# Bidirectional WKV conditioning, RWKV token/channel mixing, and a 32-expert routed feed-forward

A Trainium2 kernel in Tile, and a series of changes to it. Each change is traced through the code, then its result is given.

The kernel keeps four batch activations `xs[b]` in SBUF and handles them one batch at a time. The generator `wkv` runs two forward and two backward scans per channel chunk on VectorE, and `together` advances it step by step beside `mixes` (layernorms, time mix and channel mix) and later beside `token_mlps` (routing, shared MLP and latent projection). The expert loop then takes 32 experts in turn: TensorE writes two-bank `ps` tiles, ScalarE applies Relu and Square, VectorE scales by the routing weights and accumulates into `yl[b]`. Weights reuse the slots of `wpool`, scan temporaries live in `cpool`, and the expert tiles live in `epool`, opened after `apool` and `bpool` have closed. The framework orders all accesses by data dependencies, and a slot passes to the next tile of its tag once every accessor of the earlier tile is done.

## The inputs

The reference program's inputs, by name, type and shape:

~~~text
x: float32 [4, 512, 512]
fside_BxSxS_0: float32 [4, 512, 512]
cond_512: float32 [4, 128]
L0_cond_w: float32 [512]
L0_cond_u: float32 [512]
L0_attn_ln1_g: float32 [512]
L0_attn_ln1_b: float32 [512]
L0_attn_ln2_g: float32 [512]
L0_attn_ln2_b: float32 [512]
L0_attn_tm_w: float32 [512]
L0_attn_tm_u: float32 [512]
L0_attn_tm_mu_r: float32 [512]
L0_attn_tm_mu_k: float32 [512]
L0_attn_tm_mu_v: float32 [512]
L0_attn_tm_Wr: float32 [512, 512]
L0_attn_tm_Wk: float32 [512, 512]
L0_attn_tm_Wv: float32 [512, 512]
L0_attn_tm_Wout: float32 [512, 512]
L0_attn_cm_mu_r: float32 [512]
L0_attn_cm_mu_k: float32 [512]
L0_attn_cm_Wr: float32 [512, 512]
L0_attn_cm_Wk: float32 [512, 512]
L0_attn_cm_Wv: float32 [512, 512]
L0_cond2_w: float32 [512]
L0_cond2_u: float32 [512]
L0_ffn_gate_w: float32 [32, 512]
L0_ffn_gate_bias: float32 [32]
L0_ffn_fc1_w: float32 [256, 512]
L0_ffn_fc2_w: float32 [512, 256]
L0_ffn_w1: float32 [32, 256, 256]
L0_ffn_w2: float32 [32, 256, 256]
L0_ffn_shared_up_w: float32 [1024, 512]
L0_ffn_shared_down_w: float32 [512, 1024]
~~~

## The kernel

This version passes the check below.

~~~python
import math
from contextlib import ExitStack
import concourse.bass as bass
import concourse.tile as tile
from concourse import mybir
from concourse._compat import with_exitstack
from concourse.masks import make_identity
F32 = mybir.dt.float32
AF = mybir.ActivationFunctionType
ALU = mybir.AluOpType
AX = mybir.AxisListType
P = 128
B = 4
T = 512
C = 512
NC = C // P
E = 32
G = 4
EG = E // G
NT = T // P
BIG = 3.0e38
VECS = [
    "L0_cond_w", "L0_cond_u", "L0_cond2_w", "L0_cond2_u",
    "L0_attn_ln1_g", "L0_attn_ln1_b", "L0_attn_ln2_g", "L0_attn_ln2_b", "L0_attn_tm_u",
    "L0_attn_tm_mu_r", "L0_attn_tm_mu_k", "L0_attn_tm_mu_v", "L0_attn_cm_mu_r", "L0_attn_cm_mu_k",
]
@with_exitstack
def model_kernel(ctx: ExitStack, tc: tile.TileContext, a: dict, out: bass.AP):
    nc = tc.nc
    const = ctx.enter_context(tc.tile_pool(name="const", bufs=1))
    keep = ctx.enter_context(tc.tile_pool(name="keep", bufs=1))
    wpool = ctx.enter_context(tc.tile_pool(name="wpool", bufs=1))
    psum = ctx.enter_context(tc.tile_pool(name="psum", bufs=4, space=bass.MemoryType.PSUM))
    dram = ctx.enter_context(tc.tile_pool(name="dram", bufs=1, space=bass.MemoryType.DRAM))
    def acc_tile():
        return psum.tile([P, 2, T], F32, tag="ps", name="ps")
    def product(dst, lhs, rhs, n):
        for k in range(n):
            nc.tensor.matmul(dst, lhsT=lhs(k), rhs=rhs(k), start=(k == 0), stop=(k == n - 1))
    vec = const.tile([P, len(VECS) * NC], F32, tag="vec", name="vec")
    nc.sync.dma_start(vec, a["vecs"])
    temb = const.tile([P, B, P], F32, tag="temb", name="temb")
    nc.sync.dma_start(
        temb.rearrange("p b d -> p (b d)"),
        a["cond"].rearrange("(o b) d -> o (b d)", o=1).to_broadcast([P, B * P]),
    )
    def col(name, c):
        i = VECS.index(name) * NC + c
        return vec[:, i : i + 1]
    xs = [keep.tile([P, NC, T], F32, tag=f"x{b}", name=f"x{b}") for b in range(B)]
    nc.sync.dma_start(xs[0], a["x"][0].rearrange("c p t -> p c t"))
    tsum = const.tile([P, B], F32, tag="tsum", name="tsum")
    nc.vector.tensor_reduce(tsum, temb, axis=AX.X, op=ALU.add)
    tf = const.tile([P, B], F32, tag="tf", name="tf")
    nc.scalar.activation(tf, tsum, AF.Sigmoid)
    tf_decay = const.tile([P, B], F32, tag="tf_decay", name="tf_decay")
    nc.vector.tensor_scalar(tf_decay, tf, 0.5, 0.5, ALU.mult, ALU.add)
    tf_out = const.tile([P, B], F32, tag="tf_out", name="tf_out")
    nc.vector.tensor_scalar(tf_out, tf, 0.2, 0.8, ALU.mult, ALU.add)
    decays = {}
    for cond in ("L0_cond", "L0_cond2"):
        i = VECS.index(cond + "_w") * NC
        ew = const.tile([P, NC], F32, tag=cond + "ew", name="ew")
        nc.scalar.activation(ew, vec[:, i : i + NC], AF.Exp)
        nc.scalar.activation(ew, ew, AF.Exp, scale=-1.0)
        decays[cond] = const.tile([P, B, NC], F32, tag=cond + "decay", name="decay")
        for b in range(B):
            nc.vector.tensor_scalar(decays[cond][:, b, :], ew, tf_decay[:, b : b + 1], None, ALU.mult)
    tm_ub = const.tile([P, NC], F32, tag="tm_ub", name="tm_ub")
    i = VECS.index("L0_attn_tm_u") * NC
    nc.vector.tensor_scalar(tm_ub, vec[:, i : i + NC], math.log(1e8), None, ALU.add)
    eps = const.tile([P, 1], F32, tag="eps", name="eps")
    nc.vector.memset(eps, 1e-5)
    mean_w = const.tile([P, P], F32, tag="mean_w", name="mean_w")
    nc.vector.memset(mean_w, 1.0 / C)
    ident = const.tile([P, P], F32, tag="ident", name="ident")
    make_identity(nc, ident)
    lower = const.tile([P, G, G], F32, tag="lower", name="lower")
    nc.vector.memset(lower, 0.0)
    for g in range(1, G):
        nc.vector.memset(lower[:, g, 0:g], 1.0)
    def load(tag, src, shape):
        t = wpool.tile(shape, F32, tag=tag, name=tag)
        nc.sync.dma_start(t, src)
        return t
    cpool = ctx.enter_context(tc.tile_pool(name="cpool", bufs=1))
    def wkv(b, cond, dst):
        for c in range(NC):
            def tmp(tag, n=T, bufs=1):
                return cpool.tile([P, n], F32, tag=tag, name=tag, bufs=bufs)
            dec = decays[cond][:, b, c : c + 1]
            decb = dec.to_broadcast([P, T])
            k = tmp("k", bufs=2)
            nc.sync.dma_start(k, a["side"][b, c])
            ek = tmp("ek", bufs=2)
            nc.vector.tensor_scalar(ek, k, 30.0, None, ALU.min)
            nc.scalar.activation(ek, ek, AF.Exp)
            euk = tmp("euk", bufs=2)
            nc.vector.tensor_scalar(euk, k, col(cond + "_u", c), 30.0, ALU.add, ALU.min)
            nc.scalar.activation(euk, euk, AF.Exp)
            er = tmp("er")
            nc.scalar.activation(er, xs[b][:, c, :], AF.Exp, scale=-1.0)
            ekv = tmp("ekv", bufs=2)
            nc.gpsimd.tensor_tensor(ekv, ek, k, ALU.mult)
            eukv = tmp("eukv")
            nc.gpsimd.tensor_tensor(eukv, euk, k, ALU.mult)
            yield
            sums = []
            for which, data, own in (("den", ek, euk), ("num", ekv, eukv)):
                back = tmp("back" + which, T + 1)
                nc.gpsimd.memset(back[:, T : T + 1], 0.0)
                nc.vector.tensor_tensor_scan(back[:, T - 1 :: -1], decb, data[:, ::-1], 0.0, ALU.mult, ALU.add)
                s = tmp(which)
                nc.vector.tensor_tensor_scan(s, decb, data, 0.0, ALU.mult, ALU.add)
                nc.vector.scalar_tensor_tensor(s, back[:, 1:], dec, s, ALU.mult, ALU.add)
                nc.vector.tensor_tensor(s, s, own, ALU.add)
                sums.append(s)
                yield
            den, num = sums
            nc.vector.tensor_scalar(den, den, 1e-8, None, ALU.max)
            nc.vector.scalar_tensor_tensor(den, er, 1.0, den, ALU.add, ALU.mult)
            nc.vector.reciprocal(den, den)
            nc.vector.scalar_tensor_tensor(dst[:, c, :], num, tf_out[:, b : b + 1], den, ALU.mult, ALU.mult)
            yield
    def together(main, other):
        for _ in main:
            next(other, None)
        for _ in other:
            pass
    zpool = ctx.enter_context(tc.tile_pool(name="zpool", bufs=2))
    def new_z():
        return zpool.tile([P, NC, T], F32, tag="z", name="z")
    with tc.tile_pool(name="apool", bufs=1) as ap:
        def new(tag, n=NC, bufs=1):
            return ap.tile([P, n, T], F32, tag=tag, name=tag, bufs=bufs)
        def layernorm(src, which):
            ps = acc_tile()
            product(ps[:, 0, :], lambda k: mean_w, lambda k: src[:, k, :], NC)
            xc = new("d")
            sq = new("m", bufs=2)
            for c in range(NC):
                nc.vector.tensor_tensor(xc[:, c, :], src[:, c, :], ps[:, 0, :], ALU.subtract)
                nc.scalar.activation(sq[:, c, :], xc[:, c, :], AF.Square)
            product(ps[:, 1, :], lambda k: mean_w, lambda k: sq[:, k, :], NC)
            rstd = ap.tile([P, T], F32, tag="rstd", name="rstd")
            nc.scalar.activation(rstd, ps[:, 1, :], AF.Sqrt, bias=eps)
            nc.vector.reciprocal(rstd, rstd)
            h = ap.tile([P, NC, T + 1], F32, tag="h", name="h")
            nc.gpsimd.memset(h[:, :, 0:1], 0.0)
            d = xc
            for c in range(NC):
                nc.vector.tensor_tensor(xc[:, c, :], xc[:, c, :], rstd, ALU.mult)
                nc.scalar.activation(
                    h[:, c, 1:], xc[:, c, :], AF.Identity,
                    bias=col(f"L0_attn_{which}_b", c), scale=col(f"L0_attn_{which}_g", c),
                )
            for c in range(NC):
                nc.vector.tensor_tensor(d[:, c, :], h[:, c, 1:], h[:, c, :T], ALU.subtract)
            return h, d
        def mixed(h, d, mu):
            m = new("m", bufs=2)
            for c in range(NC):
                nc.vector.scalar_tensor_tensor(
                    m[:, c, :], d[:, c, :], col(f"L0_attn_{mu}", c), h[:, c, :T], ALU.mult, ALU.add
                )
            return m
        def dense(w, m):
            for j in range(NC // 2):
                ps = acc_tile()
                for k in range(NC):
                    for i in range(2):
                        f = 2 * j + i
                        nc.tensor.matmul(
                            ps[:, i, :], lhsT=w[:, k, f * P : (f + 1) * P], rhs=m[:, k, :],
                            start=(k == 0), stop=(k == NC - 1),
                        )
                yield slice(2 * j, 2 * j + 2), ps
        wa = {}
        def mixes(b, y):
            h, d = layernorm(y, "ln1")
            yield
            mk = mixed(h, d, "tm_mu_k")
            mv = mixed(h, d, "tm_mu_v")
            g = new("g")
            for s, ps in dense(wa["tm_Wk"], mk):
                for i in range(2):
                    c = s.start + i
                    nc.scalar.activation(g[:, c, :], ps[:, i, :], AF.Sigmoid, bias=tm_ub[:, c : c + 1])
                yield
            mr = mixed(h, d, "tm_mu_r")
            for s, ps in dense(wa["tm_Wv"], mv):
                nc.vector.tensor_tensor(g[:, s, :], g[:, s, :], ps, ALU.mult)
                yield
            for s, ps in dense(wa["tm_Wr"], mr):
                r = new("r", 2, bufs=2)
                nc.scalar.activation(r, ps, AF.Sigmoid)
                nc.vector.tensor_tensor(g[:, s, :], g[:, s, :], r, ALU.mult)
                yield
            for s, ps in dense(wa["tm_Wout"], g):
                nc.vector.tensor_tensor(y[:, s, :], y[:, s, :], ps, ALU.add)
            h, d = layernorm(y, "ln2")
            yield
            mk = mixed(h, d, "cm_mu_k")
            mr = mixed(h, d, "cm_mu_r")
            nc.gpsimd.tensor_tensor(xs[b], xs[b], y, ALU.add)
            k2 = new("g")
            for s, ps in dense(wa["cm_Wk"], mk):
                r = new("r", 2, bufs=2)
                nc.scalar.activation(r, ps, AF.Relu)
                nc.scalar.activation(k2[:, s, :], r, AF.Square)
                yield
            gate = list(dense(wa["cm_Wr"], mr))
            yield
            for (s, ps), (_, pr) in zip(dense(wa["cm_Wv"], k2), gate):
                r = new("r", 2, bufs=2)
                nc.scalar.activation(r, pr, AF.Sigmoid)
                nc.vector.tensor_tensor(r, r, ps, ALU.mult)
                nc.gpsimd.tensor_tensor(xs[b][:, s, :], xs[b][:, s, :], r, ALU.add)
                yield
        y = new("y", bufs=2)
        for _ in wkv(0, "L0_cond", y):
            pass
        for n in ("tm_Wk", "tm_Wv", "tm_Wr", "tm_Wout", "cm_Wk", "cm_Wr", "cm_Wv"):
            wa[n] = load(n, a[n], [P, NC, C])
        for b in range(1, B):
            nc.sync.dma_start(xs[b], a["x"][b].rearrange("c p t -> p c t"))
        for b in range(B):
            if b + 1 < B:
                y_next = new("y", bufs=2)
                beside = wkv(b + 1, "L0_cond", y_next)
            else:
                z = new_z()
                beside = wkv(0, "L0_cond2", z)
            together(mixes(b, y), beside)
            y = y_next
    up = [load(t, a["up"][i], [P, NC, 512]) for i, t in enumerate(("tm_Wk", "tm_Wv"))]
    down = [load(t, a["down"][i], [P, 4, C]) for i, t in enumerate(("tm_Wr", "tm_Wout"))]
    fc1 = load("cm_Wk", a["fc1"], [P, NC, 256])
    fc2 = load("cm_Wr", a["fc2"], [P, 2, C])
    gate_w = const.tile([P, NC, E], F32, tag="gate_w", name="gate_w")
    nc.sync.dma_start(gate_w, a["gate_w"])
    gate_b = const.tile([P, E], F32, tag="gate_b", name="gate_b")
    nc.sync.dma_start(gate_b, a["gate_b"].to_broadcast([P, E]))
    late = ctx.enter_context(tc.tile_pool(name="late", bufs=1))
    lat = [late.tile([P, 2, T], F32, tag=f"lat{b}", name=f"lat{b}") for b in range(B)]
    yl = [late.tile([P, 2, T], F32, tag=f"yl{b}", name=f"yl{b}") for b in range(B)]
    cw_dram = dram.tile([E, B, T], F32, tag="cw", name="cw_dram")
    with tc.tile_pool(name="bpool", bufs=1) as bp:
        def small(tag, shape):
            return bp.tile([P, *shape], F32, tag=tag, name=tag)
        def route(b, z):
            ps = acc_tile()
            for t in range(NT):
                product(
                    ps[:, 0, t * E : (t + 1) * E],
                    lambda k: z[:, k, t * P : (t + 1) * P], lambda k: gate_w[:, k, :], NC,
                )
            score = small("score", [NT, E])
            nc.scalar.activation(score.rearrange("p t e -> p (t e)"), ps[:, 0, : NT * E], AF.Sigmoid)
            sb = small("sb", [NT * G, EG])
            nc.vector.tensor_tensor(
                sb.rearrange("p (t g) e -> p t (g e)", t=NT), score,
                gate_b.unsqueeze(1).to_broadcast([P, NT, E]), ALU.add,
            )
            top = small("top", [NT * G, EG])
            for i in range(NT * G):
                nc.vector.max(out=top[:, i, :], in_=sb[:, i, :])
            gs = small("gs", [NT, G])
            nc.vector.tensor_tensor(
                gs.rearrange("p t g -> p (t g)"), top[:, :, 0], top[:, :, 1], ALU.add
            )
            other = gs.unsqueeze(2).to_broadcast([P, NT, G, G])
            own = gs.unsqueeze(3).to_broadcast([P, NT, G, G])
            ahead = small("ahead", [NT, G, G])
            equal = small("equal", [NT, G, G])
            nc.vector.tensor_tensor(ahead, other, own, ALU.is_gt)
            nc.vector.tensor_tensor(equal, other, own, ALU.is_equal)
            nc.vector.tensor_tensor(
                equal, equal, lower.unsqueeze(1).to_broadcast([P, NT, G, G]), ALU.mult
            )
            nc.vector.tensor_tensor(ahead, ahead, equal, ALU.add)
            rank = small("rank", [NT * G])
            nc.vector.tensor_reduce(
                rank, ahead.rearrange("p t g j -> p (t g) j"), axis=AX.X, op=ALU.add
            )
            on = small("on", [NT * G])
            nc.vector.tensor_scalar(on, rank, 2.0, None, ALU.is_lt)
            off = small("off", [NT * G])
            nc.vector.tensor_scalar(off, on, -1.0, BIG, ALU.add, ALU.mult)
            nc.vector.tensor_tensor(sb, sb, on.unsqueeze(2).to_broadcast([P, NT * G, EG]), ALU.mult)
            nc.vector.tensor_tensor(sb, sb, off.unsqueeze(2).to_broadcast([P, NT * G, EG]), ALU.add)
            sbt = sb.rearrange("p (t g) e -> p t (g e)", t=NT)
            top8 = small("top8", [NT, 8])
            left = small("left", [NT, E])
            for t in range(NT):
                nc.vector.max(out=top8[:, t, :], in_=sbt[:, t, :])
                nc.vector.match_replace(
                    out=left[:, t, :], in_to_replace=top8[:, t, :], in_values=sbt[:, t, :],
                    imm_value=-1.1 * BIG,
                )
            cw = bp.tile([P, NT, E], F32, tag="cw", name="cw", bufs=2)
            nc.vector.tensor_tensor(cw, left, sbt, ALU.not_equal)
            nc.vector.tensor_tensor(cw, cw, score, ALU.mult)
            norm = small("norm", [NT])
            nc.vector.tensor_reduce(norm, cw, axis=AX.X, op=ALU.add)
            nc.vector.reciprocal(norm, norm)
            nc.vector.scalar_tensor_tensor(
                cw, cw, 2.5, norm.unsqueeze(2).to_broadcast([P, NT, E]), ALU.mult, ALU.mult
            )
            return cw
        def token_mlps(b, z):
            cw = route(b, z)
            yield
            sh = bp.tile([P, 8, T], F32, tag="sh", name="sh")
            for j in range(4):
                ps = acc_tile()
                for i in range(2):
                    f = 2 * j + i
                    w, o = up[f // 4], (f % 4) * P
                    product(ps[:, i, :], lambda k: w[:, k, o : o + P], lambda k: z[:, k, :], NC)
                r = bp.tile([P, 2, T], F32, tag="r", name="r", bufs=2)
                nc.scalar.activation(r, ps, AF.Relu)
                nc.scalar.activation(sh[:, 2 * j : 2 * j + 2, :], r, AF.Square)
                yield
            ps = acc_tile()
            for i in range(2):
                product(ps[:, i, :], lambda k: fc1[:, k, i * P : (i + 1) * P], lambda k: z[:, k, :], NC)
            nc.scalar.copy(lat[b], ps)
            yield
            ps = acc_tile()
            for t in range(NT):
                nc.tensor.transpose(ps[:E, 0, t * P : (t + 1) * P], cw[:, t, :], ident)
            cwt = bp.tile([E, T], F32, tag="cwt", name="cwt")
            nc.scalar.copy(cwt, ps[:E, 0, :])
            nc.sync.dma_start(cw_dram[:, b, :], cwt)
            for j in range(2):
                ps = acc_tile()
                for i in range(2):
                    o = (2 * j + i) * P
                    product(
                        ps[:, i, :], lambda k: down[k // 4][:, k % 4, o : o + P], lambda k: sh[:, k, :], 8
                    )
                s = slice(2 * j, 2 * j + 2)
                nc.vector.tensor_tensor(xs[b][:, s, :], xs[b][:, s, :], ps, ALU.add)
                yield
        for b in range(B):
            beside, z_next = iter(()), None
            if b + 1 < B:
                z_next = new_z()
                beside = wkv(b + 1, "L0_cond2", z_next)
            together(token_mlps(b, z), beside)
            z = z_next
    room = ("cm_Wv", "tm_Wk", "tm_Wv", "tm_Wr", "tm_Wout")
    with tc.tile_pool(name="epool", bufs=2) as ep:
        def second(e, b, w2, g):
            ps = acc_tile()
            for i in range(2):
                product(ps[:, i, :], lambda k: w2[:, k, i * P : (i + 1) * P], lambda k: g[:, k, :], 2)
            if e == 0:
                nc.vector.tensor_copy(yl[b], ps)
            else:
                nc.vector.tensor_tensor(yl[b], yl[b], ps, ALU.add)
        waiting = []
        for e in range(E):
            if e % 2 == 0:
                w12 = wpool.tile([P, 2, 2, 2, 256], F32, tag=room[(e // 2) % len(room)], name="w12")
                for i in range(2):
                    nc.sync.dma_start(w12[:, i, 0], a["w1"][e + i])
                    nc.sync.dma_start(w12[:, i, 1], a["w2"][e + i])
            w1, w2 = w12[:, e % 2, 0], w12[:, e % 2, 1]
            cwb = ep.tile([P, B, T], F32, tag="cwb", name="cwb")
            nc.sync.dma_start(
                cwb.rearrange("p b t -> p (b t)"),
                cw_dram[e : e + 1].rearrange("e b t -> e (b t)").to_broadcast([P, B * T]),
            )
            for b in range(B):
                ps = acc_tile()
                for i in range(2):
                    product(
                        ps[:, i, :], lambda k: w1[:, k, i * P : (i + 1) * P], lambda k: lat[b][:, k, :], 2
                    )
                g = ep.tile([P, 2, T], F32, tag="g", name="g", bufs=4)
                nc.scalar.activation(g, ps, AF.Relu)
                nc.scalar.activation(g, g, AF.Square)
                nc.vector.tensor_tensor(g, g, cwb[:, b : b + 1, :].to_broadcast([P, 2, T]), ALU.mult)
                waiting.append((e, b, w2, g))
                if len(waiting) > 2:
                    second(*waiting.pop(0))
        for step in waiting:
            second(*step)
        for b in range(B):
            for j in range(2):
                ps = acc_tile()
                for i in range(2):
                    o = (2 * j + i) * P
                    product(ps[:, i, :], lambda k: fc2[:, k, o : o + P], lambda k: yl[b][:, k, :], 2)
                res = ep.tile([P, 2, T], F32, tag="g", name="res", bufs=4)
                nc.vector.tensor_tensor(res, xs[b][:, 2 * j : 2 * j + 2, :], ps, ALU.add)
                nc.sync.dma_start(out[b, 2 * j : 2 * j + 2].rearrange("c p t -> p c t"), res)
def kernel(**inputs):
    import numpy as np
    import concourse.bacc as bacc
    from concourse.bass_utils import run_bass_kernel_spmd
    inp = {k: np.asarray(v) for k, v in inputs.items()}
    def chunks(m, *lead):
        return m.reshape(-1, P, m.shape[-1]).transpose(1, 0, 2)
    arrays = {
        "x": inp["x"].transpose(0, 2, 1).reshape(B, NC, P, T),
        "side": inp["fside_BxSxS_0"].transpose(0, 2, 1).reshape(B, NC, P, T),
        "cond": inp["cond_512"],
        "vecs": np.concatenate([inp[n].reshape(NC, P).T for n in VECS], axis=1),
        "gate_w": chunks(inp["L0_ffn_gate_w"].T),
        "gate_b": inp["L0_ffn_gate_bias"].reshape(1, E),
        "up": np.stack([chunks(m.T) for m in np.split(inp["L0_ffn_shared_up_w"], 2, axis=0)]),
        "down": np.stack([chunks(m.T) for m in np.split(inp["L0_ffn_shared_down_w"], 2, axis=1)]),
        "fc1": chunks(inp["L0_ffn_fc1_w"].T),
        "fc2": chunks(inp["L0_ffn_fc2_w"].T),
        "w1": inp["L0_ffn_w1"].transpose(0, 2, 1).reshape(E, 2, P, 256).transpose(0, 2, 1, 3),
        "w2": inp["L0_ffn_w2"].transpose(0, 2, 1).reshape(E, 2, P, 256).transpose(0, 2, 1, 3),
    }
    for n in ("tm_Wr", "tm_Wk", "tm_Wv", "tm_Wout", "cm_Wr", "cm_Wk", "cm_Wv"):
        arrays[n] = chunks(inp["L0_attn_" + n].T)
    nc = bacc.Bacc("TRN2", target_bir_lowering=False, num_devices=1)
    feed, args = {}, {}
    for n, v in arrays.items():
        feed[f"in_{n}"] = np.ascontiguousarray(v)
        args[n] = nc.dram_tensor(f"in_{n}", v.shape, mybir.dt.from_np(v.dtype), kind="ExternalInput").ap()
    out = nc.dram_tensor("out_0", (B, NC, P, T), F32, kind="ExternalOutput").ap()
    with tile.TileContext(nc) as tc:
        model_kernel(tc, args, out)
    r = run_bass_kernel_spmd(nc, [feed], core_ids=[0])
    got = r.results[0]["out_0"]
    return np.ascontiguousarray(got.reshape(B, C, T).transpose(0, 2, 1))
~~~

## The check

Each version is built for the chip and then run in the instruction-level simulator with its race detector on. The run must end, and the outputs must be finite and agree with the reference within bounds. A version can fail by a data race (a PSUM bank conflict among them), a semaphore race, a deadlock, NaN or inf, wrong values, a read of memory that it has not written, or a refusal by the build. The simulator fills memory that was never written with NaN and refuses most reads of bytes that still belong to an earlier tile. Tile gives a tile its slot at its first write; tiles of one tag take their slots in the order in which the code first writes them, while other ready work may be reordered; a deadlock over slots is found when the kernel is built.

## Change 1, to the kernel above

~~~diff
--- before.py
+++ after.py
@@ -379,9 +379,10 @@
                     product(
                         ps[:, i, :], lambda k: w1[:, k, i * P : (i + 1) * P], lambda k: lat[b][:, k, :], 2
                     )
+                r = ep.tile([P, 2, T], F32, tag="r", name="r", bufs=2)
+                nc.scalar.activation(r, ps, AF.Relu)
                 g = ep.tile([P, 2, T], F32, tag="g", name="g", bufs=4)
-                nc.scalar.activation(g, ps, AF.Relu)
-                nc.scalar.activation(g, g, AF.Square)
+                nc.scalar.activation(g, r, AF.Square)
                 nc.vector.tensor_tensor(g, g, cwb[:, b : b + 1, :].to_broadcast([P, 2, T]), ALU.mult)
                 waiting.append((e, b, w2, g))
                 if len(waiting) > 2:
~~~

In the expert loop the Relu result now goes to a new epool tile r with two buffers, and Square reads r to write g. Two things are to be checked: whether each r slot is rewritten only after the Square that reads it, and whether epool with the added tag r fits in SBUF beside the pools still open.

`nc.scalar.activation(r, ps, AF.Relu)` writes `r`, and `nc.scalar.activation(g, r, AF.Square)` is its only reader, in the same trip. The loops make 32 × 4 = 128 such tiles over two slots. `waiting` carries `g` and never `r`, so when the third `r` is first written, the Square of the first one is already emitted and releases the slot. The first place holds.

The second is a sum of bytes per partition, before any padding. Open beside `epool` are `const` 4244, `keep` 4 × 8192, `wpool` seven tags of 8192, `cpool` 24576 plus two rows of 513 floats (4104), `zpool` 2 × 8192 and `late` eight tiles of 4096. That is 172188. The Trainium skill's page "SBUF — State Buffer" gives 224 KiB less 16 KiB of descriptor scratch, 212992 bytes, so no more than 40804 remain.

`epool` asks for `cwb` 2 × 8192, `g` 4 × 4096 and now `r` 2 × 4096, which is 40960. The pool cannot be placed, and the build stops there.

Verdict: the build refuses it.

Result: the version was refused by the build.

~~~text
ValueError: Not enough space for pool "epool" with 40 kb per partition, max_allocated=0 in MemoryType.SB. There was 39.5 kb per partition left
  Pool allocated at kernel.py:354
  line 431, in kernel: model_kernel(tc, args, out)
~~~

## Change 2, to the kernel above

~~~diff
--- before.py
+++ after.py
@@ -104,7 +104,6 @@
             nc.gpsimd.tensor_tensor(ekv, ek, k, ALU.mult)
             eukv = tmp("eukv")
             nc.gpsimd.tensor_tensor(eukv, euk, k, ALU.mult)
-            yield
             sums = []
             for which, data, own in (("den", ek, euk), ("num", ekv, eukv)):
                 back = tmp("back" + which, T + 1)
@@ -115,7 +114,6 @@
                 nc.vector.scalar_tensor_tensor(s, back[:, 1:], dec, s, ALU.mult, ALU.add)
                 nc.vector.tensor_tensor(s, s, own, ALU.add)
                 sums.append(s)
-                yield
             den, num = sums
             nc.vector.tensor_scalar(den, den, 1e-8, None, ALU.max)
             nc.vector.scalar_tensor_tensor(den, er, 1.0, den, ALU.add, ALU.mult)
@@ -147,7 +145,6 @@
             nc.vector.reciprocal(rstd, rstd)
             h = ap.tile([P, NC, T + 1], F32, tag="h", name="h")
             nc.gpsimd.memset(h[:, :, 0:1], 0.0)
-            d = xc
             for c in range(NC):
                 nc.vector.tensor_tensor(xc[:, c, :], xc[:, c, :], rstd, ALU.mult)
                 nc.scalar.activation(
@@ -155,8 +152,8 @@
                     bias=col(f"L0_attn_{which}_b", c), scale=col(f"L0_attn_{which}_g", c),
                 )
             for c in range(NC):
-                nc.vector.tensor_tensor(d[:, c, :], h[:, c, 1:], h[:, c, :T], ALU.subtract)
-            return h, d
+                nc.vector.tensor_tensor(xc[:, c, :], h[:, c, 1:], h[:, c, :T], ALU.subtract)
+            return h, xc
         def mixed(h, d, mu):
             m = new("m", bufs=2)
             for c in range(NC):
@@ -226,13 +223,14 @@
             nc.sync.dma_start(xs[b], a["x"][b].rearrange("c p t -> p c t"))
         for b in range(B):
             if b + 1 < B:
-                y_next = new("y", bufs=2)
-                beside = wkv(b + 1, "L0_cond", y_next)
+                after = new("y", bufs=2)
+                beside = wkv(b + 1, "L0_cond", after)
             else:
-                z = new_z()
-                beside = wkv(0, "L0_cond2", z)
+                after = new_z()
+                beside = wkv(0, "L0_cond2", after)
             together(mixes(b, y), beside)
-            y = y_next
+            y = after
+        z = after
     up = [load(t, a["up"][i], [P, NC, 512]) for i, t in enumerate(("tm_Wk", "tm_Wv"))]
     down = [load(t, a["down"][i], [P, 4, C]) for i, t in enumerate(("tm_Wr", "tm_Wout"))]
     fc1 = load("cm_Wk", a["fc1"], [P, NC, 256])
@@ -402,7 +400,7 @@
     import concourse.bacc as bacc
     from concourse.bass_utils import run_bass_kernel_spmd
     inp = {k: np.asarray(v) for k, v in inputs.items()}
-    def chunks(m, *lead):
+    def chunks(m):
         return m.reshape(-1, P, m.shape[-1]).transpose(1, 0, 2)
     arrays = {
         "x": inp["x"].transpose(0, 2, 1).reshape(B, NC, P, T),
~~~

The change removes two yields from wkv, writes the layernorm difference through the name xc, carries y and z through one variable after, and drops an unused parameter of chunks. Two things are to be checked: whether mixes and token_mlps each receive the tile that wkv filled for them, and whether cpool slots are rewritten only after their earlier readers with each channel emitted in fewer steps.

`mixes(0, y)` takes the tile filled by `wkv(0, "L0_cond", y)`. In trips 0 to 2 `after` is a new `y` tile, bound as `dst` when `wkv` is called, and `together` drains `other` before `y = after` runs. Each later `mixes` therefore gets the tile just filled. In trip 3 `after = new_z()` is filled by `wkv(0, "L0_cond2", after)`, and `z = after` hands it to `token_mlps(0, z)`. The first place holds.

A channel now has one yield, four per `wkv`, beside 13 in `mixes` and 8 in `token_mlps`. Only one `wkv` is alive at a time, and its own instruction order does not depend on yields. The single-slot tags `er`, `eukv`, `den`, `num` and both backs have their last reader before that yield, and the next channel writes them after it. `k`, `ek`, `euk` and `ekv` have two slots. `mixes` and `token_mlps` use no `cpool` tile, so every slot wait can be met.

`d` and `xc` named one tile, and every `chunks` call passes one argument.

Verdict: it passes the check.

Result: the version passed the check.

## Change 3, to the kernel above

~~~diff
--- before.py
+++ after.py
@@ -145,17 +145,16 @@
             rstd = ap.tile([P, T], F32, tag="rstd", name="rstd")
             nc.scalar.activation(rstd, ps[:, 1, :], AF.Sqrt, bias=eps)
             nc.vector.reciprocal(rstd, rstd)
+            nc.vector.tensor_tensor(xc, xc, rstd.unsqueeze(1).to_broadcast([P, NC, T]), ALU.mult)
             h = ap.tile([P, NC, T + 1], F32, tag="h", name="h")
             nc.gpsimd.memset(h[:, :, 0:1], 0.0)
-            d = xc
             for c in range(NC):
-                nc.vector.tensor_tensor(xc[:, c, :], xc[:, c, :], rstd, ALU.mult)
                 nc.scalar.activation(
                     h[:, c, 1:], xc[:, c, :], AF.Identity,
                     bias=col(f"L0_attn_{which}_b", c), scale=col(f"L0_attn_{which}_g", c),
                 )
-            for c in range(NC):
-                nc.vector.tensor_tensor(d[:, c, :], h[:, c, 1:], h[:, c, :T], ALU.subtract)
+            d = new("d")
+            nc.vector.tensor_tensor(d, h[:, :, 1:], h[:, :, :T], ALU.subtract)
             return h, d
         def mixed(h, d, mu):
             m = new("m", bufs=2)
~~~

In layernorm the rstd multiply and the shifted subtraction each become one instruction over all chunks, and d becomes a new tile of tag "d" instead of an alias of xc. Two things are to be checked: whether xc's last reader precedes d's first write in their single slot, and whether the broadcast rstd and the two slices of h pair the same elements as before.

Tag `"d"` has one slot, taken first by `xc`. After the rstd multiply, four Identity activations read `xc[:, c, :]` into `h[:, c, 1:]`, and no later line names `xc`, since the function returns `h, d`. `d = new("d")` follows, and its first write is the subtraction, whose inputs are both slices of `h`. All accessors of `xc` are emitted before that write, so the slot is released by the last Identity and the subtraction waits for it. The next layernorm's `xc` comes after the `mixed` calls that read this `d`. The first place holds.

`rstd.unsqueeze(1).to_broadcast([P, NC, T])` repeats the 512 values with no step over the four chunks, so element `(c, t)` of `xc` meets `rstd[t]`, the pairing of four separate multiplies. Rows of `h` are 513 long. `h[:, :, 1:]` and `h[:, :, :T]` both have shape 4 × 512 and stay inside their row, so `d[c, t]` is `h[c, t+1]` minus `h[c, t]`. Column 0 is written by the memset and columns 1 to 512 by the Identities. The second place holds.

Verdict: it passes the check.

Result: the version passed the check.

## Change 4, to the kernel above

~~~diff
--- before.py
+++ after.py
@@ -379,9 +379,10 @@
                     product(
                         ps[:, i, :], lambda k: w1[:, k, i * P : (i + 1) * P], lambda k: lat[b][:, k, :], 2
                     )
+                r = ep.tile([P, 2, T], F32, tag="r", name="r", bufs=2)
+                nc.scalar.activation(r, ps, AF.Relu)
                 g = ep.tile([P, 2, T], F32, tag="g", name="g", bufs=4)
-                nc.scalar.activation(g, ps, AF.Relu)
-                nc.scalar.activation(g, g, AF.Square)
+                nc.scalar.activation(g, r, AF.Square)
                 nc.vector.tensor_tensor(g, g, cwb[:, b : b + 1, :].to_broadcast([P, 2, T]), ALU.mult)
                 waiting.append((e, b, w2, g))
                 if len(waiting) > 2:
@@ -394,7 +395,7 @@
                 for i in range(2):
                     o = (2 * j + i) * P
                     product(ps[:, i, :], lambda k: fc2[:, k, o : o + P], lambda k: yl[b][:, k, :], 2)
-                res = ep.tile([P, 2, T], F32, tag="g", name="res", bufs=4)
+                res = ep.tile([P, 2, T], F32, tag="res", name="res")
                 nc.vector.tensor_tensor(res, xs[b][:, 2 * j : 2 * j + 2, :], ps, ALU.add)
                 nc.sync.dma_start(out[b, 2 * j : 2 * j + 2].rearrange("c p t -> p c t"), res)
 def kernel(**inputs):
~~~

The Relu result in the expert loop moves to a new tile r, which Square reads to write g, and res gets its own tag with the pool's default two buffers. Two things are to be checked: whether epool with tags r and res fits in SBUF beside the pools still open, and whether each res slot is rewritten only after its output DMA has read it.

At `epool`, `apool` and `bpool` have closed, but six SBUF pools are open. Their bytes per partition, unpadded, are `const` 4244, `keep` 32768, `wpool` 7 × 8192 = 57344, `cpool` 28680, `zpool` 16384 and `late` 32768, in total 172188. By the Trainium skill's page "SBUF — State Buffer", 16 KiB of the 224 KiB goes to descriptor scratch, which leaves about 212,800 usable and at most about 40,600 for `epool`.

`cwb` takes 2 × 8192 and `g` 4 × 4096, together 32768. `r` with `bufs=2` adds 8192, and `res`, by the pool's default `bufs=2`, adds another 8192. The request is 49152 bytes. Only about 7,800 stay free after `cwb` and `g`, so either new tag alone is already too large.

The `res` slots serve eight tiles, each written by the final add on VectorE and read only by the `dma_start` to `out`. The third `res` waits for the first one's DMA to finish, so that place holds. It is never reached, because the build cannot place the pool.

Verdict: the build refuses it.

Result: the version was refused by the build.

~~~text
ValueError: Not enough space for pool "epool" with 48 kb per partition, max_allocated=0 in MemoryType.SB. There was 39.5 kb per partition left
  Pool allocated at kernel.py:354
  line 431, in kernel: model_kernel(tc, args, out)
~~~

## Change 5, to the kernel above

~~~diff
--- before.py
+++ after.py
@@ -104,7 +104,6 @@
             nc.gpsimd.tensor_tensor(ekv, ek, k, ALU.mult)
             eukv = tmp("eukv")
             nc.gpsimd.tensor_tensor(eukv, euk, k, ALU.mult)
-            yield
             sums = []
             for which, data, own in (("den", ek, euk), ("num", ekv, eukv)):
                 back = tmp("back" + which, T + 1)
@@ -115,7 +114,6 @@
                 nc.vector.scalar_tensor_tensor(s, back[:, 1:], dec, s, ALU.mult, ALU.add)
                 nc.vector.tensor_tensor(s, s, own, ALU.add)
                 sums.append(s)
-                yield
             den, num = sums
             nc.vector.tensor_scalar(den, den, 1e-8, None, ALU.max)
             nc.vector.scalar_tensor_tensor(den, er, 1.0, den, ALU.add, ALU.mult)
~~~

The change removes two yields from wkv, leaving one per channel, so together interleaves it with mixes and token_mlps in larger steps. Two things are to be checked: whether every cpool slot's earlier readers are emitted before its next first write, and whether wkv still reads the intended xs[b] and completes dst before its consumer starts.

Within one channel the order of `wkv`'s instructions is fixed by its own text. `er` is last read by `nc.vector.scalar_tensor_tensor(den, er, 1.0, den, ALU.add, ALU.mult)`, `eukv` by the `own` add of `num`, each back by the add into `s`, and `den` and `num` by the write of `dst[:, c, :]`. All of these stand before the one remaining yield, and the next channel's first writes stand after it. `k`, `ek`, `euk` and `ekv` have two slots each. `together` drains `other`, so two `wkv` generators never interleave, and `mixes` and `token_mlps` touch no `cpool` tile. Every slot wait names work already emitted.

`wkv(b + 1, "L0_cond", y_next)` reads `xs[b + 1]`, while `mixes(b, y)` adds into `xs[b]` alone. `wkv(0, "L0_cond2", z)` runs beside `mixes(3, y)`, three trips after `mixes(0, y)` updated `xs[0]`. Beside `token_mlps(b, z)` the reader again takes `xs[b + 1]`. With four yields, `wkv` is exhausted at the fifth `next`, inside the 13 steps of `mixes` or 8 of `token_mlps`, so all of `dst` is emitted before its consumer.

Verdict: it passes the check.

Result: the version passed the check.

## Change 6, on top of change 5

~~~diff
--- before.py
+++ after.py
@@ -104,6 +104,7 @@
             nc.gpsimd.tensor_tensor(ekv, ek, k, ALU.mult)
             eukv = tmp("eukv")
             nc.gpsimd.tensor_tensor(eukv, euk, k, ALU.mult)
+            yield
             sums = []
             for which, data, own in (("den", ek, euk), ("num", ekv, eukv)):
                 back = tmp("back" + which, T + 1)
@@ -114,6 +115,7 @@
                 nc.vector.scalar_tensor_tensor(s, back[:, 1:], dec, s, ALU.mult, ALU.add)
                 nc.vector.tensor_tensor(s, s, own, ALU.add)
                 sums.append(s)
+                yield
             den, num = sums
             nc.vector.tensor_scalar(den, den, 1e-8, None, ALU.max)
             nc.vector.scalar_tensor_tensor(den, er, 1.0, den, ALU.add, ALU.mult)
@@ -193,16 +195,11 @@
                 r = new("r", 2, bufs=2)
                 nc.scalar.activation(r, ps, AF.Sigmoid)
                 nc.vector.tensor_tensor(g[:, s, :], g[:, s, :], r, ALU.mult)
-                yield
             for s, ps in dense(wa["tm_Wout"], g):
                 nc.vector.tensor_tensor(y[:, s, :], y[:, s, :], ps, ALU.add)
             h, d = layernorm(y, "ln2")
-            yield
-            mk = mixed(h, d, "cm_mu_k")
-            mr = mixed(h, d, "cm_mu_r")
-            nc.gpsimd.tensor_tensor(xs[b], xs[b], y, ALU.add)
             k2 = new("g")
-            for s, ps in dense(wa["cm_Wk"], mk):
+            for s, ps in dense(wa["cm_Wk"], mixed(h, d, "cm_mu_k")):
                 r = new("r", 2, bufs=2)
                 nc.scalar.activation(r, ps, AF.Relu)
                 nc.scalar.activation(k2[:, s, :], r, AF.Square)
~~~

The change restores wkv's two yields and, in mixes, drops two yields, passes the cm_mu_k mix directly to dense, and deletes the cm_mu_r mix and the gpsimd add of y into xs[b]. Two things are to be checked: whether xs[b] still receives y, and whether the mr read for gate is the intended mix in a slot that it still holds.

In the version it starts from, `nc.gpsimd.tensor_tensor(xs[b], xs[b], y, ALU.add)` carries `y` into `xs[b]`, and this line is deleted. The writers left are the load DMA, the gpsimd add of `r` at the end of `mixes`, and VectorE's add of `ps` in `token_mlps`. `y` itself, holding the `wkv` result plus the `tm_Wout` product, is now read only by its own update and the two layernorms. So `xs[b]` lacks the whole term `y` in all 4 × 512 columns. `res` adds that `xs[b]` to `ps` and sends it to `out`, and `er` of `"L0_cond2"` reads it too.

`gate = list(dense(wa["cm_Wr"], mr))` finds one binding of `mr`, `mixed(h, d, "tm_mu_r")` from the first layernorm. Tag `"m"` has two slots. The second layernorm's `sq` is released by its `product`, the `cm_mu_k` mix takes that slot, and `mr` keeps the other until the gate matmuls. The read is legal but of the wrong mix, a second fault.

The missing add comes earlier in `mixes`. Neither fault stops the run, and the outputs are finite but wrong.

Verdict: it gives wrong values.

Result: the version gave wrong values.

~~~text
output 0 (4, 512, 512): relative error 3.901e-01 (under 2e-2 is asked for); farthest at (0, 155, 159): 1.9539453983306885 for 6.017494201660156
~~~
